# A change to a kernel

A Trainium2 kernel in Tile. Each change is traced through the code before it is run; then its result is given, and at the end why.

## The inputs

From the reference program:

~~~python
kernel_name = 'mk_hybrid_d1_jaxref_r8_64d692'
~~~

The reference program's inputs, by name, type and shape:

~~~text
L0_attn_a_x: float32 [16, 256, 128]
L0_attn_a_wq: float32 [128, 128]
L0_attn_a_bq: float32 [128]
L0_attn_a_wk: float32 [128, 128]
L0_attn_a_bk: float32 [128]
L0_attn_a_wv: float32 [128, 128]
L0_attn_a_bv: float32 [128]
L0_attn_a_wo: float32 [128, 128]
L0_attn_a_bo: float32 [128]
L0_attn_b_W_qkv: float32 [128, 384]
L0_attn_b_b_qkv: float32 [384]
L0_attn_b_W_proj: float32 [128, 128]
L0_attn_b_b_proj: float32 [128]
L0_ffn_Wr: float32 [128, 8]
L0_ffn_Wg: float32 [8, 128, 512]
L0_ffn_Wu: float32 [8, 128, 512]
L0_ffn_Wd: float32 [8, 512, 128]
~~~

## The kernel

This version passes the check below. Parts that the changes do not touch are left out, as marked.

~~~python
import math
from contextlib import ExitStack
import concourse.bass as bass
import concourse.tile as tile
from concourse import mybir
from concourse._compat import with_exitstack
from concourse.masks import make_identity
F32 = mybir.dt.float32
F32R = mybir.dt.float32r
BF16 = mybir.dt.bfloat16
I32 = mybir.dt.int32
AF = mybir.ActivationFunctionType
ALU = mybir.AluOpType
AX = mybir.AxisListType
PSUM = bass.MemoryType.PSUM
P = 128
NH = 16
HD = 8
NQ = 4
HS = 32
NP = 8
HP = 64
TOP = HP - 2
SLOTS = HP // HD
NE = 8
HID = 512
NC = HID // P
TB = 512
NT = TB // P
SEQ = 256
EPS = 1e-5
NEG = -1.0e30
TE = 256
ET = TE // P
CAP = 17 * TE
TOKENS = 4096
W = P + 2
TILES = (2 * TOKENS - NE) // TE + NE
FREE, BUSY, BANK = range(3)
DEPTH_SCALE = 1.0 / math.sqrt(12)
# ... lines 41 to 62 left out
):
    nc = tc.nc
    xt = x.flatten_outer_dims().rearrange("(n t p) d -> n p t d", t=NT, p=P)
    ot = out.flatten_outer_dims().rearrange("(n t p) d -> n p t d", t=NT, p=P)
    NB = xt.shape[0]
    const = ctx.enter_context(tc.tile_pool(name="const", bufs=1))
    dram = ctx.enter_context(
        tc.tile_pool(name="dram", bufs=1, space=bass.MemoryType.DRAM)
    )
    def column(ap, by_pair, name):
        t = const.tile([P, 1], F32, name=name)
        if by_pair:
            ap = ap.rearrange("(g j r o) -> j r g o", j=2, r=HD, o=1)
        else:
            ap = ap.rearrange("(d o) -> d o", o=1)
        queue.dma_start(out=t, in_=ap)
        return t
    def attention_weights(wq, bq, wk, bk, wv, bv, wo, bo, scale, name):
        w, flat = {}, {}
        for k, ap in (("wk", wk), ("wq", wq)):
            flat[k] = const.tile([P, P], F32, name=f"{k}_{name}_flat", tag=f"{k}_flat")
            queue.dma_start(out=flat[k], in_=ap)
        w["bk"] = column(bk, True, f"bk_{name}")
        w["bq"] = column(bq, True, f"bq_{name}")
        w["bv"] = column(bv, False, f"bv_{name}")
        w["bo"] = const.tile([1, P], F32, name=f"bo_{name}")
        queue.dma_start(out=w["bo"], in_=bo.rearrange("(o d) -> o d", o=1))
        for k, ap in (("wv", wv), ("wo", wo)):
            w[k] = const.tile([P, P], F32, name=f"{k}_{name}")
            queue.dma_start(out=w[k], in_=ap)
        def arrange(engine):
            for k, by in (("wk", 1.0), ("wq", scale)):
                w[k] = const.tile([P, P], F32, name=f"{k}_{name}")
                engine.tensor_scalar_mul(
                    w[k].rearrange("p (j r g) -> p j r g", j=2, r=HD),
                    flat[k].rearrange("p (g j r) -> p j r g", j=2, r=HD), by,
                )
            if scale != 1.0:
                engine.tensor_scalar_mul(w["bq"], w["bq"], scale)
        w["arrange"] = arrange
        return w
    blocks = ctx.enter_context(tc.tile_pool(name="blocks", bufs=4))
    x_first = blocks.tile([P, NT, P], F32, tag="xb")
    nc.sync.dma_start(out=x_first, in_=xt[0])
    queue = nc.scalar
    weights_a = attention_weights(
        wq_a, bq_a, wk_a, bk_a, wv_a, bv_a, wo_a, bo_a, 1.0 / math.sqrt(HD), "a"
    )
    ident = const.tile([P, P], F32, name="ident")
    make_identity(nc, ident)
    ones = const.tile([P, P], F32, name="ones")
    nc.gpsimd.memset(ones, 1.0)
    minus_half = const.tile([P, NT], F32, name="minus_half")
    nc.gpsimd.memset(minus_half, -0.5)
    ones_row = ones[0:1, :]
    ident_h = const.tile([P, P], BF16, name="ident_h")
    mask_q = const.tile([P, 2, P], BF16, name="mask_q")
    half = const.tile([P, NE], F32, name="half")
    firsts = ident.rearrange("p (j r g) -> p j r g", j=2, r=HD)[:, :, 0, :]
    heads = const.tile([P, 2, HD, NP], F32, name="heads")
    order = const.tile([P, NT, NE], F32, name="order")
    before = const.tile([P, P], BF16, name="before")
    ones_h = const.tile([P, P], BF16, name="ones_h")
    regions = const.tile([P, NE], F32, name="regions")
    steps = const.tile([P, NE, CAP // TE], F32, name="steps")
    numbers = const.tile([P, TILES], F32, name="numbers")
    upto = const.tile([P, NE, NE], F32, name="upto")
    tokens = const.tile([P, NB * NT], F32, name="tokens")
    within = tokens[:, 0:ET]
    nobody = const.tile([P, 1], F32, name="nobody")
    chosen = [const.tile([P, NT + 1, NE], BF16, name=f"chosen{i}") for i in range(2)]
    rows_in = dram.tile([(NE + 1) * CAP, W], F32, name="rows_in")
    totals = [
        [dram.tile([TOKENS + P, P], F32, name=f"total{i}{j}") for j in range(2)] for i in range(2)
    ]
    blank = const.tile([P, 3 * W], F32, name="blank")
    wr_sb = const.tile([P, NE], F32, name="wr_sb")
    def zeros():
        yield sy.dma_start(
            out=rows_in[NE * CAP : NE * CAP + TE, :].rearrange("(s p) d -> p s d", p=P),
            in_=blank[:, 0 : ET * W].rearrange("p (s d) -> p s d", s=ET),
        )
        for first, second in totals:
            flat = second.rearrange("(p a m) d -> p a (m d)", p=P, m=3)
            for k, m in ((0, 4), (4, 8), (8, 11)):
                to = flat[:, k:m, :]
                yield sy.dma_start(
                    out=to,
                    in_=blank[:, 0 : 3 * P].unsqueeze(1).to_broadcast([P, to.shape[1], 3 * P]),
                )
            yield sy.dma_start(out=first[TOKENS : TOKENS + P, :], in_=blank[:, 0:P])
    slots = [const.tile([P, 2, NT], I32, name=f"slots{n}") for n in range(NB)]
    vs = [const.tile([P, NT, NH, HS], F32, name=f"v{i}") for i in range(3)]
    qs = [const.tile([P, NP, TB], F32R, name=f"q{i}") for i in range(3)]
    ks = [const.tile([P, NP, TB], F32R, name=f"k{i}") for i in range(3)]
    sums = [const.tile([P, P], F32, name=f"sums{i}") for i in range(2)]
    tops = [const.tile([P, P], F32, name=f"tops{i}") for i in range(2)]
    class InOrder:
        def __init__(self, engine):
            self.engine = engine
        def __getattr__(self, name):
            method = getattr(self.engine, name)
            def call(*args, **kwargs):
                return tc.keep_in_program_order(method(*args, **kwargs))
            return call
    te, ve, se, po, sy = (
        InOrder(e) for e in (nc.tensor, nc.vector, nc.scalar, nc.gpsimd, nc.sync)
    )
    def mask():
        po.tensor_copy(ident_h, ident)
        po.memset(mask_q, 0.0)
        for i in range(2):
            po.affine_select(
                out=mask_q[:, i, :], in_=mask_q[:, i, :], compare_op=ALU.is_ge, fill=NEG,
                base=0, pattern=[[-1, P]], channel_multiplier=1,
            )
    def later_constants():
        po.memset(blank, 0.0)
        po.memset(half, 0.5)
        sy.dma_start(out=wr_sb, in_=wr)
        alike = const.tile([P, 2, NP], F32, name="alike")
        ve.tensor_reduce(
            alike, ident.rearrange("p (j r g) -> p j g r", j=2, r=HD), AX.X, ALU.add
        )
        po.tensor_copy(heads, alike.unsqueeze(2).to_broadcast([P, 2, HD, NP]))
        po.memset(ones_h, 1.0)
        po.memset(before, 1.0)
        po.affine_select(
            out=before, in_=before, compare_op=ALU.is_gt, fill=0.0,
            base=0, pattern=[[1, P]], channel_multiplier=-1,
        )
        po.memset(upto, 1.0)
        po.affine_select(
            out=upto, in_=upto, compare_op=ALU.is_ge, fill=0.0,
            base=0, pattern=[[1, NE], [-1, NE]], channel_multiplier=0,
        )
        for t, pattern, base, by_partition in (
            (order, [[0, NT], [-1, NE]], NE, 0),
            (regions, [[CAP, NE]], 0, 0),
            (steps, [[0, NE], [TE, CAP // TE]], 0, 0),
            (numbers, [[1, TILES]], 0, 0),
            (tokens, [[P, NB * NT]], 0, 1),
            (nobody, [[0, 1]], TOKENS, 1),
        ):
            po.iota(
                t, pattern=pattern, base=base, channel_multiplier=by_partition,
                allow_small_or_imprecise_dtypes=True,
            )
        for t in (*chosen, *sums, *tops):
            po.memset(t, 0.0)
    def prepared(i):
        for t in (ks, qs) if i else ():
            for g in range(0, NP, 4):
                po.memset(t[i].bitcast(F32)[:, g : g + 4, :], 0.0)
                yield 1, FREE
        for j in range(2):
            row = j * HP + TOP
            sy.dma_start(
                out=ks[i].bitcast(F32)[row : row + 2, :, :].rearrange("p g (a m) -> p (g a) m", m=P),
                in_=ones[0:2, :].unsqueeze(1).to_broadcast([2, NP * NT, P]),
            )
        po.memset(vs[i], 0.0)
        po.memset(vs[i].rearrange("p t h r -> p (t h) r")[:, :, 0:1], 1.0)
    def moments(pool, xb, whole=False):
        mv = pool.tile([P, NT, 2], F32, tag="mv")
        for t in range(NT):
            if t == NT // 2 and not whole:
                yield 1, BUSY
            st = pool.tile([P, nc.vector.BN_STATS_DIM], F32, tag="st", bufs=4)
            ve.bn_stats(st, xb[:, t, :])
            ve.bn_aggr(mv[:, t, :], st)
        rstd = pool.tile([P, NT], F32, tag="rstd")
        po.tensor_scalar_add(rstd, mv[:, :, 1], EPS)
        po.tensor_tensor(rstd, rstd, minus_half, ALU.pow)
        return mv, rstd
    def normed(xn, xb, mv, rstd):
        for t in range(NT):
            ve.tensor_scalar(
                xn[:, t, :], xb[:, t, :], mv[:, t, 0:1], rstd[:, t : t + 1],
                ALU.subtract, ALU.mult,
            )
    def turned_block(pool, psum, xn):
        ps = psum.tile([P, TB], F32, tag="mm")
        for t in range(NT):
            te.transpose(ps[:, bass.ts(t, P)], xn[:, t, :], ident)
        xnT = pool.tile([P, TB], F32, tag="xnT")
        se.copy(xnT, ps)
        return xnT
    def best(pool, values, tag):
        top = pool.tile([P, NT], F32, tag=f"top{tag}")
        ve.tensor_reduce(top, values, AX.X, ALU.max)
        one = pool.tile([P, NT, NE], F32, tag=f"one{tag}")
        wide = [P, NT, NE]
        ve.tensor_tensor(one, values, top.unsqueeze(2).to_broadcast(wide), ALU.is_equal)
        ve.tensor_tensor(one, one, order, ALU.mult)
        key = pool.tile([P, NT], F32, tag=f"key{tag}")
        ve.tensor_reduce(key, one, AX.X, ALU.max)
        ve.tensor_tensor(one, one, key.unsqueeze(2).to_broadcast(wide), ALU.is_equal)
        return top, one
    def route(pool, psum, n, xb, free, sent):
        mv, rstd = yield from moments(pool, xb)
        yield 1, BUSY
        both_rows = pool.tile([P, 2, NT, W], F32, tag="both_rows", bufs=2)
        xn = both_rows[:, 0, :, 0:P]
        normed(xn, xb, mv, rstd)
        po.tensor_copy(
            both_rows[:, :, :, P],
            tokens[:, n * NT : (n + 1) * NT].unsqueeze(1).to_broadcast([P, 2, NT]),
        )
        yield 1, BANK
        xnT = turned_block(pool, psum, xn)
        se.copy(both_rows[:, 1, :, 0:P], xn)
        yield 2, BANK
        ps = psum.tile([P, NT, NE], F32, tag="mm")
        for t in range(NT):
            te.matmul(ps[:, t, :], lhsT=xnT[:, bass.ts(t, P)], rhs=wr_sb, start=True, stop=True)
        lg = pool.tile([P, NT, NE], F32, tag="lg")
        ve.tensor_copy(lg, ps)
        top1, one1 = best(pool, lg, 1)
        yield 1, BUSY
        rest = pool.tile([P, NT, NE], F32, tag="rest")
        ve.scalar_tensor_tensor(rest, one1, -3.0e38, lg, ALU.mult, ALU.add)
        top2, one2 = best(pool, rest, 2)
        yield 1, BUSY
        both = chosen[n % 2]
        ve.tensor_tensor(both[:, 0:NT, :], one1, one2, ALU.add)
        share = pool.tile([P, 2, NT], F32, tag="share")
        ve.tensor_tensor(share[:, 1], top2, top1, ALU.subtract)
        yield 1, BANK
        se.activation(share[:, 1], share[:, 1], AF.Exp)
        ps = psum.tile([P, NT + 1, NE], F32, tag="mm")
# ... lines 294 to 303 left out
        place = pool.tile([P, NT, NE], F32, tag="place")
# ... lines 305 to 307 left out
        after = pool.tile([P, NE], F32, tag="after")
        ve.tensor_tensor(after, ps[:, NT, :], free[0], ALU.add)
        free[0] = after
        row = pool.tile([P, 2, NT], F32, tag="row")
        for s, one in enumerate((one1, one2)):
            mine = pool.tile([P, NT, NE], F32, tag=f"mine{s}")
# ... lines 314 to 333 left out
    def tiles_of(pool, free):
        count = pool.tile([P, NE], F32, tag="count")
        nc.vector.tensor_tensor(count, free, regions, ALU.subtract)
        more = pool.tile([P, NE, CAP // TE], F32, tag="more")
        nc.vector.tensor_tensor(
            more, count.unsqueeze(2).to_broadcast([P, NE, CAP // TE]), steps, ALU.is_gt
        )
        need = pool.tile([P, NE], F32, tag="need")
        nc.vector.tensor_reduce(need, more, AX.X, ALU.add)
        sums_to = pool.tile([P, NE, NE], F32, tag="sums_to")
        nc.vector.tensor_tensor(
            sums_to, need.unsqueeze(1).to_broadcast([P, NE, NE]), upto, ALU.mult
        )
        end = pool.tile([P, NE], F32, tag="end")
        nc.vector.tensor_reduce(end, sums_to, AX.X, ALU.add)
        wide = [P, TILES, NE]
        past = pool.tile([P, TILES, NE + 1], F32, tag="past")
        nc.vector.memset(past[:, :, 0:1], 1.0)
        nc.vector.tensor_tensor(
            past[:, :, 1:], numbers.unsqueeze(2).to_broadcast(wide),
            end.unsqueeze(1).to_broadcast(wide), ALU.is_ge,
        )
        expert = pool.tile([P, TILES], F32, tag="expert")
        nc.vector.tensor_reduce(expert, past[:, :, 1:], AX.X, ALU.add)
        mine = pool.tile(wide, F32, tag="mine")
        nc.vector.tensor_tensor(mine, past[:, :, 1:], need.unsqueeze(1).to_broadcast(wide), ALU.mult)
        skipped = pool.tile([P, TILES], F32, tag="skipped")
        nc.vector.tensor_reduce(skipped, mine, AX.X, ALU.add)
        nc.vector.tensor_tensor(skipped, numbers, skipped, ALU.subtract)
        nc.vector.tensor_scalar_mul(skipped, skipped, float(TE))
        first = pool.tile([P, TILES], F32, tag="first")
        nc.vector.scalar_tensor_tensor(first, expert, float(CAP), skipped, ALU.mult, ALU.add)
        nc.vector.tensor_scalar_min(first, first, float(NE * CAP))
        table = pool.tile([P, 2, TILES], I32, tag="table")
        nc.vector.tensor_scalar_min(table[:, 0, :], expert, float(NE - 1))
        nc.vector.tensor_copy(table[:, 1, :], first)
        nc.vector.tensor_tensor(mine, past[:, :, 0:NE], past[:, :, 1:], ALU.subtract)
        nc.vector.tensor_tensor(mine, mine, free.unsqueeze(1).to_broadcast(wide), ALU.mult)
        left = pool.tile([P, TILES], F32, tag="left")
        nc.vector.tensor_reduce(left, mine, AX.X, ALU.add)
        nc.vector.tensor_tensor(left, left, first, ALU.subtract)
        return table, left
    def number(at, largest):
        reg = nc.sync.alloc_register()
        tc.keep_in_program_order(nc.sync.load(reg, at, bass_reorder=False))
        return nc.sync.snap(reg, donate=True, min_val=0, max_val=largest)
    def pads(free, sent):
        ends = tables.tile([P, NE], I32, tag="ends")
        ve.tensor_copy(ends, free)
        for e in range(NE):
            r = number(ends[0:1, e : e + 1], e * CAP + TOKENS)
            pad = sy.dma_start(
                out=rows_in[bass.ds(r, TE), :].rearrange("(s p) d -> p s d", p=P),
                in_=blank[:, 0 : ET * W].rearrange("p (s d) -> p s d", s=ET),
            )
            tc.declare_no_dep(pad.ins, group=sent[0], reason="no row is written twice")
            tc.add_to_no_dep_group(sent[0], pad.ins)
            sent.append(pad)
    def tokens_of(total, n):
        return total[n * TB : (n + 1) * TB, :].rearrange("(t p) d -> p t d", p=P)
    def output_bias(w, pool, psum, name):
        wide = pool.tile([P, P], F32, tag="wide", bufs=1)
        po.tensor_copy(wide, w["bv"].to_broadcast([P, P]))
        ps = psum.tile([P, P], F32, tag="mm")
        te.matmul(ps, lhsT=wide, rhs=w["wo"], start=True, stop=False)
        te.matmul(ps, lhsT=ones_row, rhs=w["bo"], start=False, stop=True)
        w["extra"] = const.tile([P, P], F32, name=f"extra_{name}")
        se.copy(w["extra"], ps)
    weights_b = {}
    def second_weights(pool, psum):
        nonlocal queue
        queue = sy
        w = attention_weights(
            wqkv_b[:, 0:P], bqkv_b[0:P], wqkv_b[:, P : 2 * P], bqkv_b[P : 2 * P],
            wqkv_b[:, 2 * P : 3 * P], bqkv_b[2 * P : 3 * P], wo_b, bo_b, 1.0, "b",
        )
        yield 16, FREE
        w["arrange"](po)
        weights_b.update(w)
        yield 4, BANK
        output_bias(weights_b, pool, psum, "b")
    def attention(w, causal, name):
        with ExitStack() as own:
            pool = own.enter_context(tc.tile_pool(name=f"att_{name}", bufs=2))
            psum = own.enter_context(tc.tile_pool(name=f"att_{name}_mm", bufs=1, space=PSUM))
            psum_s = own.enter_context(tc.tile_pool(name=f"att_{name}_s", bufs=3, space=PSUM))
            psum_v = own.enter_context(tc.tile_pool(name=f"att_{name}_v", bufs=1, space=PSUM))
            used = TB - P if causal else TB
            first = P if causal else 0
            each = 2 * NQ * 2
            lag = each // 2 + 6
            def loaded(n):
                if causal and n == 0:
                    xs[n] = x_first
                    return None
                xb = blocks.tile([P, NT, P], F32, tag="xb")
                sy.dma_start(out=xb, in_=xt[n] if causal else tokens_of(totals[0][0], n))
                xs[n] = xb
                if not causal:
                    more = pool.tile([P, NT, P], F32, tag="more", bufs=1)
                    sy.dma_start(out=more, in_=tokens_of(totals[0][1], n))
                    return more
            def project(n):
                more = loaded(n)
                xb = xs[n]
                yield 3, FREE
                if not causal:
                    po.tensor_tensor(xb, xb, more, ALU.add)
                    yield 1, BUSY
                mv, rstd = yield from moments(pool, xb, n < (1 if causal else 2))
                yield 2, BUSY
                if causal and n == 0:
                    w["arrange"](ve)
                xn = pool.tile([P, NT, P], F32, tag="xn", bufs=1)
                normed(xn, xb, mv, rstd)
                yield 1, BANK
                xnT = turned_block(pool, psum, xn)
                def biased(weights, bias, tag):
                    ps = psum.tile([P, TB], F32, tag="mm")
                    te.matmul(ps, lhsT=w[weights], rhs=xnT, start=True, stop=True)
                    to = pool.tile([P, TB], F32, tag=tag, bufs=1)
                    se.activation(to, ps, AF.Identity, bias=w[bias])
                    return to
                def halves(of, tag):
                    hi = pool.tile([P, TB], F32R, tag=f"{tag}_hi", bufs=1)
                    lo = pool.tile([P, TB], F32R, tag=f"{tag}_lo", bufs=1)
                    se.copy(hi, of)
                    po.tensor_tensor(lo, of, hi.bitcast(F32), ALU.subtract)
                    return hi, lo
# ... lines 463 to 475 left out
                else:
# ... lines 477 to 479 left out
                    hi = pool.tile([P, TB], F32R, tag="q_hi", bufs=1)
                    lo = pool.tile([P, TB], F32R, tag="q_lo", bufs=1)
# ... lines 482 to 493 left out
                pv = psum.tile([P, NT, P], F32, tag="mm")
# ... lines 495 to 508 left out
                )
            def lay(to, parts, order, queue=sy):
                for i, slot in enumerate(order):
                    queue.dma_start(
                        out=to.bitcast(F32)[slot : slot + P - SLOTS + 1 : SLOTS, :, :],
                        in_=parts[i // 2].bitcast(F32),
                    )
            def sums_of(n, at, of, junk):
                for b in range(2):
                    se.activation(
                        junk.rearrange("p t d -> p (t d)")[:, 0:SEQ], of[:, bass.ts(b, SEQ)], AF.Abs,
                        accum_out=sums[n % 2][:, at + b : at + b + 1],
                    )
            def scales(n, q, k, junk):
                flat_heads = heads.rearrange("p j r g -> p (j r g)")
                sums_of(n, 0, k, junk)
                ab = pool.tile([P, TB], F32, tag="ab", bufs=1)
                sq_sum = pool.tile([P, 2], F32, tag="sq_sum")
# ... lines 527 to 533 left out
                ps = psum.tile([P, TB], F32, tag="mm")
                te.transpose(ps[:, 0:P], sums[n % 2], ident)
                k_top = pool.tile([2, 2, NP], F32, tag="k_top")
# ... lines 537 to 540 left out
                x_top = pool.tile([HS + 2, 1], F32, tag="x_top")
                ve.tensor_reduce(x_top[HS : HS + 2, :], ps[HS : HS + 2, 0:P], AX.X, ALU.max)
                tp = tops[n % 2]
                ve.tensor_copy(
                    tp[0:2, :].rearrange("p (j r g) -> p j r g", j=2, r=HD),
                    k_top.unsqueeze(2).to_broadcast([2, 2, HD, NP]),
                )
                ve.tensor_copy(tp[HS : HS + 2, :], x_top[HS : HS + 2, :].to_broadcast([2, P]))
                yield 1, BANK
                ps = psum.tile([P, 2 * P], F32, tag="mm")
                te.transpose(ps[:, 0:P], tp, ident)
                te.matmul(ps[:, P : P + 2], lhsT=flat_heads, rhs=sq_sum, start=True, stop=True)
                top = pool.tile([P, HS + 2], F32, tag="top")
                ve.tensor_copy(top, ps[:, 0 : HS + 2])
                den = pool.tile([P, 2], F32, tag="den")
                ve.tensor_copy(den, ps[:, P : P + 2])
                po.tensor_tensor(den, den, half[:, 0:2], ALU.pow)
                yield 2, BANK
                ps = psum.tile([P, 2, SEQ], F32, tag="mm")
                te.matmul(
                    ps.rearrange("p b s -> p (b s)"), lhsT=flat_heads, rhs=ab,
                    start=True, stop=True,
                )
                term = pool.tile([P, 2], F32, tag="term")
                ve.tensor_reduce(term, ps, AX.X, ALU.max)
                ve.tensor_tensor(den, den, top[:, HS : HS + 2], ALU.mult)
                ve.reciprocal(den, den)
                by = pool.tile([P, 2], F32, tag="by")
                ve.tensor_scalar_mul(by, den, 2.0)
                return by, (term, top, den)
            def constants(n, term, top, den):
                ve.tensor_tensor(term, term, term, ALU.mult)
                k_two = pool.tile([P, 2], F32, tag="k_two")
                ve.tensor_tensor(k_two, top[:, 0:2], top[:, 0:2], ALU.mult)
                ve.tensor_tensor(term, term, k_two, ALU.add)
                ve.tensor_tensor(term, term, den, ALU.mult)
                spread = pool.tile([P, 2, 2, NP], F32, tag="spread")
                for b in range(2):
                    ve.tensor_scalar_mul(spread[:, b], firsts, term[:, b : b + 1])
                yield 1, BANK
                ps = psum.tile([P, 2, 2 * NP], F32, tag="mm")
# ... lines 582 to 585 left out
                term = pool.tile([P, 2, 2 * NP], F32, tag="constants")
                ve.tensor_copy(term, ps)
                terms[n] = term
            def rows_scores(n, b, g):
                q, k = qs[n % 3], ks[n % 3]
                s = psum_s.tile([P, 2, TB], F32, tag="s")
# ... lines 592 to 603 left out
            def rows_maxima(n, b, g, s):
                if causal:
                    for j in range(2):
                        te.matmul(
                            s[:, j, :].rearrange("p (c m) -> p c m", m=SEQ)[:, :, 0:P],
                            lhsT=ident_h, rhs=mask_q, start=False, stop=True,
                        )
                ve.tensor_reduce(
                    maxima[n, b][:, :, :, g].rearrange("p c j -> p j c"),
                    s[:, :, 0:used].rearrange("p j (c m) -> p j c m", m=P if causal else SEQ),
                    AX.X, ALU.max, negate=True,
                )
            def lay_maxima(n, b):
                mx = maxima.pop((n, b)).rearrange("p c j g -> p c (j g)")
                m = pool.tile([P, 2, NH], F32, tag="m")
# ... lines 619 to 626 left out
                parts = pool.tile([P, 2, 2, 2, NP], F32, tag="parts")
# ... lines 628 to 630 left out
                ps = psum.tile([2 * NH, SEQ], F32, tag="mm")
# ... lines 632 to 635 left out
                turned = pool.tile([2 * NH, SEQ], F32, tag="turned", bufs=1)
# ... lines 637 to 643 left out
            def exponentials(n, b, g, p):
                q, k = qs[n % 3], ks[n % 3]
                s = psum_s.tile([P, 2, TB], F32, tag="s")
# ... lines 647 to 663 left out
            def values(n, b, f, p, av):
                for kt in range(2):
                    lo = first * kt
                    for i in range(4):
                        te.matmul(
                            av[i * HS : (i + 1) * HS, f % 2, lo:SEQ],
                            lhsT=vs[n % 3][:, 2 * b + kt, 4 * f + i, :],
                            rhs=p[:, i, SEQ * kt : SEQ * kt + SEQ - lo],
                            start=kt == 0, stop=kt == 1,
                        )
            def collect(n, b, f, av, o):
                au = pool.tile([P, 2, SEQ], F32, tag="au")
                se.copy(au, av)
                yield 2, BANK
                ps = psum.tile([P, 2, 2, 4, HS], F32, tag="mm")
# ... lines 679 to 685 left out
                inv = pool.tile([P, 2, 8], F32, tag="inv")
                ve.reciprocal(inv, ps[:, :, :, 0])
                width = 4 * HD
                ve.tensor_tensor(
# ... lines 690 to 692 left out
                    ps[:, :, :, 1 : 1 + HD],
                    inv.unsqueeze(3).to_broadcast([P, 2, 8, HD]), ALU.mult,
                )
                if b == 1 and f == NQ - 1:
                    later(1, BANK, finish(n, outs.pop(n)))
            def finish(n, o):
                ps = psum.tile([P, TB], F32, tag="mm")
                for t in range(NT):
                    te.transpose(ps[:, bass.ts(t, P)], o[:, t, :], ident)
                oT = pool.tile([P, TB], F32, tag="oT", bufs=1)
                se.copy(oT, ps)
                yield 2, BANK
                ps = psum.tile([P, NT, P], F32, tag="mm")
                for t in range(NT):
                    te.matmul(
                        ps[:, t, :], lhsT=oT[:, bass.ts(t, P)], rhs=w["wo"], start=True, stop=True
                    )
                ve.tensor_tensor(xs[n], ps, xs[n], ALU.add)
                sy.dma_start(out=tokens_of(totals[0 if causal else 1][0], n), in_=xs[n])
                yield 1, BUSY
                yield from route(pool, psum, n, xs.pop(n), free, sent)
            xs, terms, maxima, outs, avs, ps_of = {}, {}, {}, {}, {}, {}
            free = [regions]
            sent = [f"rows_{name}"]
            rounds = [
                (n, b, f, i)
                for n in range(NB) for b in range(2) for f in range(NQ) for i in range(2)
            ]
            tasks = []
            at = 0
            def later(rounds_on, kind, task, rank=1):
                tasks.append((at + rounds_on, kind, rank, task))
            def due():
                now = sorted((t for t in tasks if t[0] <= at), key=lambda t: (t[2], t[0]))
                kinds = [t[1] for t in now]
                over = at >= len(rounds)
                banks = 2 if over or kinds.count(BANK) > 2 else 1
                busy = 4 if over or len(kinds) - kinds.count(FREE) > 3 else 2
                for task in now:
                    _, kind, rank, steps = task
# ... lines 733 to 740 left out
            def fill():
                for _ in zeros():
                    yield 8, FREE
# ... lines 744 to 771 left out
            while at < len(rounds) + lag + 4 or tasks:
                if at < len(rounds):
                    n, b, f, i = rounds[at]
                    if f == 0 and i == 0:
                        mx = pool.tile([P, 3 if causal else 2, 2, NP], F32, tag="maxima")
                        maxima[n, b] = mx
                    s = rows_scores(n, b, 2 * f + i)
                if 0 <= at - lag < len(rounds):
                    m, c, e, h = rounds[at - lag]
                    if h == 0:
                        p = pool.tile([P, 4, TB], F32, tag="p")
# ... lines 783 to 789 left out
                if 0 <= at - lag - 3 < len(rounds) and rounds[at - lag - 3][3] == 0:
                    m, c, e, _ = rounds[at - lag - 3]
                    if e % 2 == 0:
                        av = psum_v.tile([P, 2, SEQ], F32, tag="av")
                        avs[m, c] = av
                    values(m, c, e, ps_of.pop((m, c, e)), avs[m, c])
                    if e % 2 == 1:
                        if m not in outs:
                            o = pool.tile([P, NT, P], F32, tag="o", bufs=1)
# ... lines 799 to 803 left out
            found = tiles_of(tables, free[0])
            pads(free[0], sent)
            return *found, sent[1:]
    def experts(name, tiles, sums, last):
        with ExitStack() as own:
            pool = own.enter_context(tc.tile_pool(name=f"ffn_{name}", bufs=2))
            psum = own.enter_context(tc.tile_pool(name=f"ffn_{name}_mm", bufs=1, space=PSUM))
            psum_h = own.enter_context(tc.tile_pool(name=f"ffn_{name}_h", bufs=2, space=PSUM))
            psum_y = own.enter_context(tc.tile_pool(name=f"ffn_{name}_y", bufs=2, space=PSUM))
            table, left, sent = tiles
            def fetch(i):
                e = number(table[0:1, 0, i : i + 1], NE - 1)
                r = number(table[0:1, 1, i : i + 1], (NE + 1) * CAP - TE)
                x_in = pool.tile([P, ET, W], F32, tag="x_in", bufs=6)
                load = nc.sync.dma_start(
                    out=x_in,
                    in_=rows_in[bass.ds(r, TE), :].rearrange("(s p) d -> p s d", p=P),
                )
                for scatter in sent if i == 0 else ():
                    tc.add_manual_dep(
                        load.ins, scatter.ins.name,
                        mybir.DependencyInfo(
                            mybir.DependencyClass.Sync, mybir.DependencyReason.DATA
                        ),
                        reason="every row has landed",
                    )
                w_g = pool.tile([P, HID], F32, tag="w_g", bufs=4)
                nc.sync.dma_start(
                    out=w_g, in_=wg[bass.ds(e, 1), :, :].rearrange("o p h -> p (o h)")
                )
                w_u = pool.tile([P, HID], F32, tag="w_u", bufs=4)
                nc.sync.dma_start(
                    out=w_u, in_=wu[bass.ds(e, 1), :, :].rearrange("o p h -> p (o h)")
                )
                w_d = pool.tile([P, NC, P], F32, tag="w_d", bufs=5)
                nc.sync.dma_start(
                    out=w_d, in_=wd[bass.ds(e, 1), :, :].rearrange("o (c p) d -> p (o c) d", p=P)
                )
                return x_in, w_g, w_u, w_d
            def turned(x_in):
                ps = psum.tile([P, TE], F32, tag="mm")
                for s in range(ET):
                    nc.tensor.transpose(ps[:, bass.ts(s, P)], x_in[:, s, 0:P], ident)
                xT = pool.tile([P, TE], F32, tag="xT")
                nc.vector.tensor_copy(xT, ps)
                return xT
            def places(i, x_in):
                here = pool.tile([P, ET], F32, tag="here")
                nc.vector.tensor_scalar(here, within, left[:, i : i + 1], None, ALU.is_lt)
                nc.vector.scalar_tensor_tensor(
                    here, x_in[:, :, P], nobody, here, ALU.subtract, ALU.mult
                )
                to = pool.tile([P, ET], I32, tag="to", bufs=6)
                nc.vector.tensor_scalar(to, here, nobody, None, ALU.add)
                return to
            def finish(py, i, x_in):
                to = places(i, x_in)
                y = pool.tile([P, ET, P], F32, tag="y_out", bufs=4)
                nc.vector.tensor_tensor(
                    y, py, x_in[:, :, P + 1 : P + 2].to_broadcast([P, ET, P]), ALU.mult
                )
                for s in range(ET):
                    nc.gpsimd.indirect_dma_start(
                        out=sums[(i * ET + s) % 2],
                        out_offset=bass.IndirectOffsetOnAxis(ap=to[:, s : s + 1], axis=0),
                        in_=y[:, s, :], in_offset=None, compute_op=ALU.add,
                    )
            def down(s, w_d, hs, py, i, x_in):
                for c in range(NC):
                    nc.tensor.matmul(
                        py[:, s, :], lhsT=hs[c][:, bass.ts(s, P)], rhs=w_d[:, c, :],
                        start=c == 0, stop=c == NC - 1,
                    )
                if s == ET - 1:
                    finish(py, i, x_in)
            ready = [fetch(0), fetch(1)]
            xT = turned(ready[0][0])
            previous = None
            for i in range(TILES):
                x_in, w_g, w_u, w_d = ready.pop(0)
                this = xT
                if i < TILES - 2:
                    ready.append(fetch(i + 2))
                py = psum_y.tile([P, ET, P], F32, tag="y")
                hs = []
                for c in range(NC):
                    pg = psum_h.tile([P, TE], F32, tag="g", bufs=3)
                    nc.tensor.matmul(
                        pg, lhsT=w_g[:, bass.ts(c, P)], rhs=this, start=True, stop=True
                    )
                    pu = psum_h.tile([P, TE], F32, tag="u")
                    nc.tensor.matmul(
                        pu, lhsT=w_u[:, bass.ts(c, P)], rhs=this, start=True, stop=True
                    )
                    if c > 0 and previous is not None and c <= ET:
                        down(c - 1, *previous)
                    if c == NC // 2 and i < TILES - 1:
                        xT = turned(ready[0][0])
                    sg = pool.tile([P, TE], F32, tag="sg")
                    nc.scalar.activation(sg, pg, AF.Silu)
                    h = pool.tile([P, TE], F32, tag="h", bufs=2 * NC)
                    nc.vector.tensor_tensor(h, pu, sg, ALU.mult)
                    hs.append(h)
                previous = (w_d, hs, py, i, x_in)
            for s in range(ET):
                down(s, *previous)
            if last:
                for n in range(NB):
                    a = blocks.tile([P, NT, P], F32, tag="xb")
                    nc.sync.dma_start(out=a, in_=tokens_of(sums[0], n))
                    b = pool.tile([P, NT, P], F32, tag="b", bufs=3)
                    nc.sync.dma_start(out=b, in_=tokens_of(sums[1], n))
                    nc.vector.tensor_tensor(a, a, b, ALU.add)
                    nc.sync.dma_start(out=ot[n], in_=a)
    tables = ctx.enter_context(tc.tile_pool(name="tables", bufs=1))
    experts("a", attention(weights_a, True, "a"), totals[0], False)
    experts("b", attention(weights_b, False, "b"), totals[1], True)
_INS = [
    "L0_attn_a_x", "L0_attn_a_wq", "L0_attn_a_bq", "L0_attn_a_wk", "L0_attn_a_bk", "L0_attn_a_wv",
    "L0_attn_a_bv", "L0_attn_a_wo", "L0_attn_a_bo", "L0_attn_b_W_qkv", "L0_attn_b_b_qkv",
    "L0_attn_b_W_proj", "L0_attn_b_b_proj", "L0_ffn_Wr", "L0_ffn_Wg", "L0_ffn_Wu", "L0_ffn_Wd",
]
_OUTS = [((16, 256, 128), "float32")]
def kernel(**inputs):
    import numpy as _np
    import concourse.bacc as _bacc
    import concourse.tile as _tile
    from concourse import mybir as _mybir
    from concourse.bass_utils import run_bass_kernel_spmd as _run
    nc = _bacc.Bacc("TRN2", target_bir_lowering=False, num_devices=1)
    arrays, args = {}, []
    for name in _INS:
        a = _np.ascontiguousarray(inputs[name])
        arrays[f"in_{name}_dram"] = a
        args.append(
            nc.dram_tensor(
                f"in_{name}_dram", a.shape, _mybir.dt.from_np(a.dtype), kind="ExternalInput"
            ).ap()
        )
    for i, (shape, dtype) in enumerate(_OUTS):
        dt = _mybir.dt.from_np(_np.dtype(dtype))
        args.append(nc.dram_tensor(f"out_{i}_dram", shape, dt, kind="ExternalOutput").ap())
# ... lines 946 to 951 left out
~~~

## The check

Each version is built for the chip and then run in the instruction-level simulator with its race detector on. The run must end, and the outputs must be finite and agree with the reference within bounds. A version can fail by a data race, a semaphore race, a deadlock, NaN or inf, wrong values, a read of memory that it has not written, or a refusal by the build. The simulator fills memory that was never written with NaN and refuses most reads of bytes that still belong to an earlier tile. Tile gives a tile its slot at its first write; tiles of one tag take their slots in the order in which the code first writes them, while other ready work may be reordered; a deadlock over slots is found when the kernel is built.

## Change 1, to the kernel above

~~~diff
--- before.py
+++ after.py
@@ -34,6 +34,7 @@
 ET = TE // P
 CAP = 17 * TE
 TOKENS = 4096
+SUM = TOKENS + P
 W = P + 2
 TILES = (2 * TOKENS - NE) // TE + NE
 FREE, BUSY, BANK = range(3)
@@ -63,7 +64,6 @@
 ):
     nc = tc.nc
     xt = x.flatten_outer_dims().rearrange("(n t p) d -> n p t d", t=NT, p=P)
-    ot = out.flatten_outer_dims().rearrange("(n t p) d -> n p t d", t=NT, p=P)
     NB = xt.shape[0]
     const = ctx.enter_context(tc.tile_pool(name="const", bufs=1))
     dram = ctx.enter_context(
@@ -117,7 +117,7 @@
     ones_row = ones[0:1, :]
     ident_h = const.tile([P, P], BF16, name="ident_h")
     mask_q = const.tile([P, 2, P], BF16, name="mask_q")
-    half = const.tile([P, NE], F32, name="half")
+    half = const.tile([P, 2], F32, name="half")
     firsts = ident.rearrange("p (j r g) -> p j r g", j=2, r=HD)[:, :, 0, :]
     heads = const.tile([P, 2, HD, NP], F32, name="heads")
     order = const.tile([P, NT, NE], F32, name="order")
@@ -127,30 +127,28 @@
     steps = const.tile([P, NE, CAP // TE], F32, name="steps")
     numbers = const.tile([P, TILES], F32, name="numbers")
     upto = const.tile([P, NE, NE], F32, name="upto")
-    tokens = const.tile([P, NB * NT], F32, name="tokens")
-    within = tokens[:, 0:ET]
+    tokens = const.tile([P, 2, NB * NT], F32, name="tokens")
+    within = tokens[:, 0, 0:ET]
     nobody = const.tile([P, 1], F32, name="nobody")
     chosen = [const.tile([P, NT + 1, NE], BF16, name=f"chosen{i}") for i in range(2)]
     rows_in = dram.tile([(NE + 1) * CAP, W], F32, name="rows_in")
-    totals = [
-        [dram.tile([TOKENS + P, P], F32, name=f"total{i}{j}") for j in range(2)] for i in range(2)
-    ]
-    blank = const.tile([P, 3 * W], F32, name="blank")
+    totals = [dram.tile([2 * SUM, P], F32, name=f"total{i}") for i in range(2)]
+    blank = const.tile([P, 3 * P], F32, name="blank")
     wr_sb = const.tile([P, NE], F32, name="wr_sb")
     def zeros():
         yield sy.dma_start(
             out=rows_in[NE * CAP : NE * CAP + TE, :].rearrange("(s p) d -> p s d", p=P),
             in_=blank[:, 0 : ET * W].rearrange("p (s d) -> p s d", s=ET),
         )
-        for first, second in totals:
-            flat = second.rearrange("(p a m) d -> p a (m d)", p=P, m=3)
+        for total in totals:
+            flat = total[SUM : 2 * SUM, :].rearrange("(p a m) d -> p a (m d)", p=P, m=3)
             for k, m in ((0, 4), (4, 8), (8, 11)):
                 to = flat[:, k:m, :]
                 yield sy.dma_start(
                     out=to,
                     in_=blank[:, 0 : 3 * P].unsqueeze(1).to_broadcast([P, to.shape[1], 3 * P]),
                 )
-            yield sy.dma_start(out=first[TOKENS : TOKENS + P, :], in_=blank[:, 0:P])
+            yield sy.dma_start(out=total[TOKENS:SUM, :], in_=blank[:, 0:P])
     slots = [const.tile([P, 2, NT], I32, name=f"slots{n}") for n in range(NB)]
     vs = [const.tile([P, NT, NH, HS], F32, name=f"v{i}") for i in range(3)]
     qs = [const.tile([P, NP, TB], F32R, name=f"q{i}") for i in range(3)]
@@ -201,7 +199,7 @@
             (regions, [[CAP, NE]], 0, 0),
             (steps, [[0, NE], [TE, CAP // TE]], 0, 0),
             (numbers, [[1, TILES]], 0, 0),
-            (tokens, [[P, NB * NT]], 0, 1),
+            (tokens, [[SUM, 2], [P, NB * NT]], 0, 1),
             (nobody, [[0, 1]], TOKENS, 1),
         ):
             po.iota(
@@ -267,7 +265,7 @@
         normed(xn, xb, mv, rstd)
         po.tensor_copy(
             both_rows[:, :, :, P],
-            tokens[:, n * NT : (n + 1) * NT].unsqueeze(1).to_broadcast([P, 2, NT]),
+            tokens[:, :, n * NT : (n + 1) * NT],
         )
         yield 1, BANK
         xnT = turned_block(pool, psum, xn)
@@ -389,8 +387,16 @@
             tc.declare_no_dep(pad.ins, group=sent[0], reason="no row is written twice")
             tc.add_to_no_dep_group(sent[0], pad.ins)
             sent.append(pad)
-    def tokens_of(total, n):
-        return total[n * TB : (n + 1) * TB, :].rearrange("(t p) d -> p t d", p=P)
+    def tokens_of(total, i, n):
+        first = i * SUM + n * TB
+        return total[first : first + TB, :].rearrange("(t p) d -> p t d", p=P)
+    def wait_for(load, scatters):
+        for scatter in scatters:
+            tc.add_manual_dep(
+                load.ins, scatter.ins.name,
+                mybir.DependencyInfo(mybir.DependencyClass.Sync, mybir.DependencyReason.DATA),
+                reason="every row has landed",
+            )
     def output_bias(w, pool, psum, name):
         wide = pool.tile([P, P], F32, tag="wide", bufs=1)
         po.tensor_copy(wide, w["bv"].to_broadcast([P, P]))
@@ -412,7 +418,7 @@
         weights_b.update(w)
         yield 4, BANK
         output_bias(weights_b, pool, psum, "b")
-    def attention(w, causal, name):
+    def attention(w, causal, name, landed=()):
         with ExitStack() as own:
             pool = own.enter_context(tc.tile_pool(name=f"att_{name}", bufs=2))
             psum = own.enter_context(tc.tile_pool(name=f"att_{name}_mm", bufs=1, space=PSUM))
@@ -427,11 +433,13 @@
                     xs[n] = x_first
                     return None
                 xb = blocks.tile([P, NT, P], F32, tag="xb")
-                sy.dma_start(out=xb, in_=xt[n] if causal else tokens_of(totals[0][0], n))
+                load = sy.dma_start(out=xb, in_=xt[n] if causal else tokens_of(totals[0], 0, n))
                 xs[n] = xb
                 if not causal:
-                    more = pool.tile([P, NT, P], F32, tag="more", bufs=1)
-                    sy.dma_start(out=more, in_=tokens_of(totals[0][1], n))
+                    more = pool.tile([P, NT, P], F32, tag="more" if n else "o", bufs=1)
+                    second = (sy if n else se).dma_start(out=more, in_=tokens_of(totals[0], 1, n))
+                    for on in (load, second) if n == 0 else ():
+                        wait_for(on, landed)
                     return more
             def project(n):
                 more = loaded(n)
@@ -554,7 +562,7 @@
                 ve.tensor_copy(top, ps[:, 0 : HS + 2])
                 den = pool.tile([P, 2], F32, tag="den")
                 ve.tensor_copy(den, ps[:, P : P + 2])
-                po.tensor_tensor(den, den, half[:, 0:2], ALU.pow)
+                po.tensor_tensor(den, den, half, ALU.pow)
                 yield 2, BANK
                 ps = psum.tile([P, 2, SEQ], F32, tag="mm")
                 te.matmul(
@@ -708,7 +716,7 @@
                         ps[:, t, :], lhsT=oT[:, bass.ts(t, P)], rhs=w["wo"], start=True, stop=True
                     )
                 ve.tensor_tensor(xs[n], ps, xs[n], ALU.add)
-                sy.dma_start(out=tokens_of(totals[0 if causal else 1][0], n), in_=xs[n])
+                sy.dma_start(out=tokens_of(totals[0 if causal else 1], 0, n), in_=xs[n])
                 yield 1, BUSY
                 yield from route(pool, psum, n, xs.pop(n), free, sent)
             xs, terms, maxima, outs, avs, ps_of = {}, {}, {}, {}, {}, {}
@@ -804,13 +812,14 @@
             found = tiles_of(tables, free[0])
             pads(free[0], sent)
             return *found, sent[1:]
-    def experts(name, tiles, sums, last):
+    def experts(name, tiles, total, last):
         with ExitStack() as own:
             pool = own.enter_context(tc.tile_pool(name=f"ffn_{name}", bufs=2))
             psum = own.enter_context(tc.tile_pool(name=f"ffn_{name}_mm", bufs=1, space=PSUM))
             psum_h = own.enter_context(tc.tile_pool(name=f"ffn_{name}_h", bufs=2, space=PSUM))
             psum_y = own.enter_context(tc.tile_pool(name=f"ffn_{name}_y", bufs=2, space=PSUM))
             table, left, sent = tiles
+            added = []
             def fetch(i):
                 e = number(table[0:1, 0, i : i + 1], NE - 1)
                 r = number(table[0:1, 1, i : i + 1], (NE + 1) * CAP - TE)
@@ -819,14 +828,8 @@
                     out=x_in,
                     in_=rows_in[bass.ds(r, TE), :].rearrange("(s p) d -> p s d", p=P),
                 )
-                for scatter in sent if i == 0 else ():
-                    tc.add_manual_dep(
-                        load.ins, scatter.ins.name,
-                        mybir.DependencyInfo(
-                            mybir.DependencyClass.Sync, mybir.DependencyReason.DATA
-                        ),
-                        reason="every row has landed",
-                    )
+                if i == 0:
+                    wait_for(load, sent)
                 w_g = pool.tile([P, HID], F32, tag="w_g", bufs=4)
                 nc.sync.dma_start(
                     out=w_g, in_=wg[bass.ds(e, 1), :, :].rearrange("o p h -> p (o h)")
@@ -863,11 +866,15 @@
                     y, py, x_in[:, :, P + 1 : P + 2].to_broadcast([P, ET, P]), ALU.mult
                 )
                 for s in range(ET):
-                    nc.gpsimd.indirect_dma_start(
-                        out=sums[(i * ET + s) % 2],
+                    add = nc.gpsimd.indirect_dma_start(
+                        out=total,
                         out_offset=bass.IndirectOffsetOnAxis(ap=to[:, s : s + 1], axis=0),
                         in_=y[:, s, :], in_offset=None, compute_op=ALU.add,
                     )
+                    group = f"added_{name}"
+                    tc.declare_no_dep(add.ins, group=group, reason="a row takes one addition")
+                    tc.add_to_no_dep_group(group, add.ins)
+                    added.append(add)
             def down(s, w_d, hs, py, i, x_in):
                 for c in range(NC):
                     nc.tensor.matmul(
@@ -908,16 +915,21 @@
             for s in range(ET):
                 down(s, *previous)
             if last:
+                def rows_of(of, n):
+                    return of.rearrange("(p n m) d -> n p m d", p=P, m=NT)[n]
                 for n in range(NB):
                     a = blocks.tile([P, NT, P], F32, tag="xb")
-                    nc.sync.dma_start(out=a, in_=tokens_of(sums[0], n))
-                    b = pool.tile([P, NT, P], F32, tag="b", bufs=3)
-                    nc.sync.dma_start(out=b, in_=tokens_of(sums[1], n))
+                    b = pool.tile([P, NT, P], F32, tag="b", bufs=4)
+                    for i, t, queue in ((0, a, nc.sync), (1, b, nc.scalar)):
+                        load = queue.dma_start(out=t, in_=rows_of(total[i * SUM : i * SUM + TOKENS, :], n))
+                        if n == 0:
+                            wait_for(load, added)
                     nc.vector.tensor_tensor(a, a, b, ALU.add)
-                    nc.sync.dma_start(out=ot[n], in_=a)
+                    (nc.sync, nc.scalar)[n % 2].dma_start(out=rows_of(out.flatten_outer_dims(), n), in_=a)
+            return added
     tables = ctx.enter_context(tc.tile_pool(name="tables", bufs=1))
-    experts("a", attention(weights_a, True, "a"), totals[0], False)
-    experts("b", attention(weights_b, False, "b"), totals[1], True)
+    landed = experts("a", attention(weights_a, True, "a"), totals[0], False)
+    experts("b", attention(weights_b, False, "b", landed), totals[1], True)
 _INS = [
     "L0_attn_a_x", "L0_attn_a_wq", "L0_attn_a_bq", "L0_attn_a_wk", "L0_attn_a_bk", "L0_attn_a_wv",
     "L0_attn_a_bv", "L0_attn_a_wo", "L0_attn_a_bo", "L0_attn_b_W_qkv", "L0_attn_b_b_qkv",
~~~

### Trace

1. The hunks, in order.
- `SUM = TOKENS + P` = 4224.
- `ot` removed.
- `half` shrinks to [P, 2].
- `tokens` becomes [P, 2, 32]; each layer's pair of totals becomes one DRAM tile [8448, 128]; `blank` shrinks to 384 columns; `zeros` is re-sliced.
- iota pattern `[[SUM, 2], [P, NB*NT]]`.
- `route` copies both planes of `tokens` into column P of `both_rows`.
- `tokens_of` takes a half index; `wait_for` adds Sync dependencies.
- `loaded`: block 0's `more` takes tag "o" and the scalar queue; waits on `landed` only for n == 0.
- `pow` reads `half` whole; attention's `finish` writes half 0.
- `experts`: scatters go to one `total` in no-dep group `added_a` or `added_b`.
- Final loop: new row mapping `rows_of`, two queues, `b` bufs 4, waits only for n == 0.

2. Shapes. `blank[:, 0 : ET * W]` needs 260 columns and `3 * P` needs 384; both fit in 384. Rows 4224..8447 number 4224 = 128 × 11 × 3, so a = 11 matches the slices (0,4), (4,8), (8,11). `total[TOKENS:SUM]` is 128 rows. `half` [P, 2] matches `den` [P, 2]. Uses of `half` in left-out lines of `route` cannot be seen.

3. Indices. `tokens[p, i, k]` = 4224i + 128k + p, largest 4224 + 3968 + 127 = 8319 < 8320 = SUM + TOKENS, exact in fp32. `within` is still 128s + p. In `places`, a live row gives `(token − nobody) × 1 + nobody` = token, and a dead row gives 4096 + p, inside half 0's spare rows. The first choice lands in half 0, on top of the residual written by attention's `finish`. The second lands in the zeroed half 1. This assumes that `both_rows[:, s]` goes to choice s; those lines of `route` are left out. Each live row then takes exactly one addition, and indices are unique within one scatter.

4. Is "a row takes one addition" true for all rows? Not for rows 4096..4223. With TILES = 8184 // 256 + 8 = 39, surplus tiles get `first` = NE·CAP, and partial tiles have dead rows. Both scatter into 4096 + p: s = 0 and s = 1 of one surplus tile hit the same 128 rows. In the old code each of the two totals had its scatters chained by Tile's tracking. Now `declare_no_dep` removes that chain. The Trainium skill, "DMA: Bandwidth & Descriptors", states that an accumulating DMA beside another write of the same bytes can lose an update. No load reads those rows: `tokens_of` stops at row 4095 of half 0 and `rows_of` slices `i*SUM : i*SUM + TOKENS`. The values are unharmed, but two unordered read-modify-writes of the same DRAM bytes remain. The `pads` group is a different case, since its rows do not overlap. Whether the detector exempts a declared group is not shown by the printed lines.

5. Scatter against earlier writers. The no-dep declaration names only the group. The `zeros` DMAs and attention's store of `xs[n]` are outside it, so the group does not cut those edges. The first `fetch` also waits on `sent`, which follows `route`. If `zeros` runs in the left-out scheduling lines as before, half 1 and the spare rows are written before the first add.

6. Readers in attention b. n = 0: `load` on sync and `second` on scalar both wait for all 78 scatters in `landed`. n = 1..7: both loads go on `sy`, which keeps program order behind block 0's `load`. A semaphore wait for a DMA sits on the issuing sequencer before dispatch, as the same skill page states. The later sync loads therefore issue after the wait has passed. All the scatters come from the one gpsimd queue, and the waits cover each of them. This closes the read-after-add question for attention b.

7. Tag "o" for block 0's `more`. Its shape [P, 4, 128] fp32 and bufs=1 match `o`. Its only reader is `po.tensor_tensor(xb, xb, more, ALU.add)` in `project(0)`. The first `o` is written in `collect`, at least `lag + 3` = 17 rounds later, so the slot is free by then and no cycle forms. The scalar DMA stalls ACT until the scatters land. The scatters need only experts a's `Silu` work, which precedes this DMA in the code. Tag "more" still exists for n ≥ 1, so SBUF use is unchanged.

8. Final loop, mapping. `(p n m)` with p = 128, m = 4 gives n = 8 and row 32p + 4n + m. The same mapping is used for both halves and for `out`, so row r of the output is the sum of row r and row SUM + r. Each partition moves 2 KiB contiguously. The eight output writes are disjoint: block 0 covers rows 32p..32p+3 and block 7 covers 32p+28..32p+31.

9. Final loop, ordering. Here the queues are raw `nc.sync` and `nc.scalar`, not `sy` and `se`, and only n == 0 calls `wait_for`. Loads for n = 1..3 have free slots: `xb` has 4, all released after attention b, and `b` has 4. Tag order keeps them behind block 0's loads: tiles of one tag are first written in code order, and `a` is always loaded on sync, `b` always on scalar. Tile's own read-after-write tracking of `total` comes on top of this. The loads are not members of the group, so that tracking applies. If it records every group member, the loads are safe. If it keeps only the last scatter, the tracking makes the load for n = 1 wait on that one alone. On sync it still cannot be ready earlier than that scatter's completion. Even then the last scatter's full count shows that the earlier ones have landed: on the gpsimd queue all 16 engines post the +1, each after that engine's earlier writes. If block 0's loads become ready in the scheduler's model at the same moment, they go first by priority too and cover the rest. The Trainium skill does not say how the tracker treats a group.

10. Legality and space. The accumulate stays on gpsimd, and the plain loads and stores on the scalar queue are HWDGE copies without a cast. Before padding, SBUF changes by +2048 bytes for `b` in the ffn pool, +128 for `tokens`, −24 each for `blank` and `half`; the growth is small. PSUM is untouched. A wait on 78 DMAs is of the same kind as the existing wait on `sent`.

11. Weighing. Shapes, indices, values and slot use all close. One exposure remains, a data race. It is the set of unordered accumulates into spare rows 4096..4223 during experts a. It arises on every input, because surplus or partial tiles always exist: 8192 rows fill 32 tiles of 39. The overlap is in the actual bytes, the declared reason is false for these rows, and no line orders the DMAs. A declared group changes Tile's dependencies, not the DMAs that execute, so a detector watching executed accesses would see overlapping writes with no wait between them. The forecast is a data race on the spare rows of `totals[0]`.

Verdict before the run: it fails with a data race (chance of passing: 40 in 100).

### Result

The version failed with a data race.

~~~text
RaceCondition: Single-core race (core 0)
READ(total0_106) without proper synchronization with prior op WRITE(total0_106) that updates DMASW2_49 to 176, but this READ only waited on DMASW2_49 >= 160. Both are SDMA packets (numbered per (queue, engine) ring, over the whole run, in the order their producers registered them): prior is packet #82 on SWDGE queue 0 (qPoolDynamic) engine 0; current is packet #83 on SWDGE queue 0 (qPoolDynamic) engine 0: same ring (engine 0), but no packet from #82 up to (not including) #83 carries DMB, and a bit on the later packet itself orders nothing before it. Remedy: DMB on the earlier packet (or one be [cut]
Prior Instruction I-5607 :  PL DMACopy wait:S[DVE_49]>=791 out=[dt.float32@total0_106_set:[[128, 8448], [1, 128]]] in=[dt.float32@y_5603_set:[[256, 128], [1, 128]], dt.int32@to_5601_set:[[2, 128], [1, 1]], R[Pool_last_index_5605]] queue=qPoolDynamic mode=Copy oob_is_err=True cce_op=AluOpType.add single_packet=False ant_dge_precooked=False  update:S[DMASW2_49]+=16
Current Instruction I-5610 :  PL DMACopy wait:S[DMASW3_49]>=160 out=[dt.float32@total0_106_set:[[128, 8448], [1, 128]]] in=[dt.float32@y_5603_set+128:[[256, 128], [1, 128]], dt.int32@to_5601_set+1:[[2, 128], [1, 1]], R[Pool_last_index_5608]] queue=qPoolDynamic mode=Copy oob_is_err=True cce_op=AluOpType.add single_packet=False ant_dge_precooked=False  update:S[DMASW3_49]+=16
~~~

## Trying a fix

Step 4 found it: I-5607 and I-5610 are scatters `s` = 0 and 1 of one tile `y_5603` into `total0_106`. DMASW2_49 to 176 is the prior's update; the current waits on DMASW3_49. Dead rows need separate destinations; step 9's final loads get waits too. The remedy text is cut.

~~~diff
--- before.py
+++ after.py
@@ -133,5 +133,5 @@
     chosen = [const.tile([P, NT + 1, NE], BF16, name=f"chosen{i}") for i in range(2)]
     rows_in = dram.tile([(NE + 1) * CAP, W], F32, name="rows_in")
-    totals = [dram.tile([2 * SUM, P], F32, name=f"total{i}") for i in range(2)]
+    totals = [dram.tile([2 * SUM + TILES * TE, P], F32, name=f"total{i}") for i in range(2)]
     blank = const.tile([P, 3 * P], F32, name="blank")
     wr_sb = const.tile([P, NE], F32, name="wr_sb")
@@ -142,6 +142,6 @@
         )
         for total in totals:
-            flat = total[SUM : 2 * SUM, :].rearrange("(p a m) d -> p a (m d)", p=P, m=3)
-            for k, m in ((0, 4), (4, 8), (8, 11)):
+            flat = total[SUM : 2 * SUM + TILES * TE, :].rearrange("(p a m) d -> p a (m d)", p=P, m=3)
+            for k, m in ((0, 12), (12, 24), (24, 37)):
                 to = flat[:, k:m, :]
                 yield sy.dma_start(
@@ -854,9 +854,11 @@
                 here = pool.tile([P, ET], F32, tag="here")
                 nc.vector.tensor_scalar(here, within, left[:, i : i + 1], None, ALU.is_lt)
-                nc.vector.scalar_tensor_tensor(
-                    here, x_in[:, :, P], nobody, here, ALU.subtract, ALU.mult
-                )
+                spare = pool.tile([P, ET], F32, tag="spare")
+                nc.vector.tensor_scalar_add(spare, within, float(2 * SUM + i * TE))
+                far = pool.tile([P, ET], F32, tag="far")
+                nc.vector.tensor_tensor(far, x_in[:, :, P], spare, ALU.subtract)
+                nc.vector.tensor_tensor(here, here, far, ALU.mult)
                 to = pool.tile([P, ET], I32, tag="to", bufs=6)
-                nc.vector.tensor_scalar(to, here, nobody, None, ALU.add)
+                nc.vector.tensor_tensor(to, here, spare, ALU.add)
                 return to
             def finish(py, i, x_in):
@@ -923,6 +925,5 @@
                     for i, t, queue in ((0, a, nc.sync), (1, b, nc.scalar)):
                         load = queue.dma_start(out=t, in_=rows_of(total[i * SUM : i * SUM + TOKENS, :], n))
-                        if n == 0:
-                            wait_for(load, added)
+                        wait_for(load, added)
                     nc.vector.tensor_tensor(a, a, b, ALU.add)
                     (nc.sync, nc.scalar)[n % 2].dma_start(out=rows_of(out.flatten_outer_dims(), n), in_=a)
~~~

Dead row p of subtile s in tile i now goes to 8448 + 256i + 128s + p, so no two scatters of a layer share a row, and the declared reason holds. The largest index, 18431, fits the 18432 rows and is exact in fp32. The zeroed part is 14208 = 128 × 37 × 3 rows. SBUF grows only by two small tiles in the ffn pool. Remaining risks are the larger zeroing DMAs and how left-out lines use the totals. Chance of passing: 80 in 100.

The patched version passed the check.

The run confirms that separate spare rows end the race in the simulator; the patched version was not run on a chip. The patch cures the fault: the executed scatters no longer share a spare row, and the group stays. It gives up DRAM space, with 9984 more rows per total to zero. The waits on the final loads for n ≥ 1 are not proven to be needed: tag order already keeps these loads behind block 0's. That live rows stay distinct rests on left-out lines of `route`.

## Why change 1 failed

The rule is from the Trainium skill, "DMA: Bandwidth & Descriptors": a shared queue does not make one DMA's read wait for an earlier DMA's write, and the full completion semaphore shows that the first one's data has landed. An accumulating scatter reads its destination, so this holds between two of them. Before the change, `sums[(i * ET + s) % 2]` split each tile's pair over two tensors, and Tile chained the scatters into each.

A chip would likely be unharmed (not run): no load reads rows 4096..4223, so a lost addition there reaches no output.

The trace in hindsight. Step 4 decided it, with the pair, the spare rows and the cut chain. The result settles its doubt: the detector does not exempt a declared group. The message does not say whether the tile is surplus or partial. Steps 3, 5 and 7 rested on left-out lines of `route` and the scheduling, and step 11 guessed how the detector works. The final loads of step 9 are not the fault: the message names another pair, and tag order keeps the loads for n ≥ 1 behind block 0's waited loads on each queue.

To carry over. When accumulating scatters are put in a no-dependency group, check every destination row, the dummy rows of idle lanes included, for two DMAs that can be in flight together. One queue does not order the second one's read after the first one's write.
